# A change to a kernel

A Trainium2 kernel in raw Bass. Each change is traced through the code before it is run; then its result is given, and at the end why.

## The inputs

From the reference program:

~~~python
kernel_name = 'mk_dlrm_tower_d1_rec_r8_d11b2b'
~~~

The reference program's inputs, by name, type and shape:

~~~text
dense_ctx: float32 [512, 16]
ids: int32 [512, 32]
tbl_0: float32 [1000, 16]
tbl_1: float32 [1000, 16]
tbl_2: float32 [1250, 16]
tbl_3: float32 [125000, 16]
tbl_4: float32 [1000, 16]
tbl_5: float32 [125000, 16]
tbl_6: float32 [1250, 16]
tbl_7: float32 [125000, 16]
tbl_8: float32 [1000, 16]
tbl_9: float32 [125000, 16]
tbl_10: float32 [125000, 16]
tbl_11: float32 [125000, 16]
tbl_12: float32 [125000, 16]
tbl_13: float32 [12500, 16]
tbl_14: float32 [125000, 16]
tbl_15: float32 [1000, 16]
tbl_16: float32 [12500, 16]
tbl_17: float32 [1000, 16]
tbl_18: float32 [1000, 16]
tbl_19: float32 [1250, 16]
tbl_20: float32 [1000, 16]
tbl_21: float32 [1000, 16]
tbl_22: float32 [1250, 16]
tbl_23: float32 [1000, 16]
tbl_24: float32 [1250, 16]
tbl_25: float32 [1000, 16]
tbl_26: float32 [1250, 16]
tbl_27: float32 [12500, 16]
tbl_28: float32 [1000, 16]
tbl_29: float32 [12500, 16]
tbl_30: float32 [12500, 16]
tbl_31: float32 [12500, 16]
W_top1: float32 [208, 512]
b_top1: float32 [512]
W_top2: float32 [512, 256]
b_top2: float32 [256]
W_top3: float32 [256, 1]
L0_rec_W0: float32 [32, 32, 64]
L0_rec_W1: float32 [32, 64, 64]
L0_rec_W2: float32 [32, 64, 64]
~~~

## The kernel

This version passes the check below.

~~~python
from contextlib import ExitStack
import concourse.bass as bass
from concourse import mybir
F32 = mybir.dt.float32
I32 = mybir.dt.int32
ALU = mybir.AluOpType
ACT = mybir.ActivationFunctionType
AX = mybir.AxisListType
BATCH, FIELDS, DIM = 512, 32, 16
HID = 64
P = 128
TILES = BATCH // P
ROW = DIM * P
CH = 512
PC = 2 * CH
PAIRS = 2 * TILES
KT = FIELDS * HID // P
UNIT = 2
UNITS = KT // UNIT
DENSE = 16
TOP1, TOP2 = 512, 256
M1, M2 = TOP1 // P, TOP2 // P
A_STEP, B_STEP, B_LEFT = 2, 1, 5
L0_TILES = ((0, 1), (2,), (4, 5))
L0_HALVED = (0, 4)
L0_COLS = 6
WRAP = A_STEP * 15 + B_STEP * 7 + KT
X0ROWS = A_STEP * 15 + B_LEFT * 7 + 1
W0_COLS = A_STEP * 15 + B_STEP * 7 + L0_COLS
NU = 14
ZR = 4
PZR = 2
HOT = ((18, 20, 22, 24), (0, 26), (2,), (1,), (25,), (17, 19, 21, 23))
HP, HOT_C = 125, 10
HOT_TABLES = [t for group in HOT for t in group]
COLD = [t for t in range(FIELDS) if t not in HOT_TABLES]
EVEN_GROUPS = sum(group[0] % 2 == 0 for group in HOT)
def hot_place(t):
    return 2 * DIM * (t % 8 // 2), t // 8, t % 2
assert all(t % 2 == (n >= EVEN_GROUPS) for n, group in enumerate(HOT) for t in group)
assert all(len({hot_place(t)[0] for t in group}) == len(group) for group in HOT)
POOL_AT = {(1, 0): (), (2, 0): (3, 6)}
for _p in range(1, PAIRS):
    POOL_AT[1, _p] = (2, 5) if _p < 5 else (2, 5, 7)
    POOL_AT[2, _p] = (3, 6) if _p < 5 else (3, 5, 7)
GATHERS = {(1, 0): 6, (2, 0): 6, (1, 1): 8, (2, 1): 8, (1, 2): 8, (2, 2): 7, (1, 3): 8, (2, 3): 7, (1, 4): 6}
assert sum(GATHERS.values()) == 2 * FIELDS
TRANSPOSE_AT, DENSE_AT, MLP3_AT = 5, 4, 1
class Job:
    def __init__(self, number, layer, pair):
        self.number, self.layer, self.pair = number, layer, pair
        self.bank = number % 2
        self.units = []
class Unit:
    def __init__(self, pos, tiles, on_pool, index, contracted):
        self.pos, self.tiles, self.on_pool, self.index, self.contracted = pos, tiles, on_pool, index, contracted
def plan():
    order = [(0, 0)]
    for p in range(PAIRS):
        order.append((1, p))
        if p + 1 < PAIRS:
            order.append((0, p + 1))
        order.append((2, p))
    jobs, made, contracted = {}, {True: 0, False: 0}, 0
    for number, (layer, p) in enumerate(order):
        job = jobs[layer, p] = Job(number, layer, p)
        tiles = L0_TILES if layer == 0 else [(UNIT * u, UNIT * u + 1) for u in range(UNITS)]
        for pos, ts in enumerate(tiles):
            on_pool = layer > 0 and pos in POOL_AT[layer, p]
            contracted += 1
            job.units.append(Unit(pos, ts, on_pool, made[on_pool], contracted))
            made[on_pool] += 1
        job.end = contracted
    return jobs
JOBS = plan()
ORDER = sorted(JOBS.values(), key=lambda j: j.number)
CONTRACTED = {(u.on_pool, u.index): u.contracted for j in ORDER for u in j.units}
def slot_of(p, u):
    return (UNITS * p + u) % NU
def loads_of(p, u):
    return 16 * UNIT * ((UNITS * p + u) // NU + 1)
def program(nc, dense_ctx, ids, tables, w_top1, b_top1, w_top2, b_top2, w_top3, w0, w1, w2, out):
    ctx = ExitStack()
    with ctx:
        def sb(name, shape, dt=F32):
            return ctx.enter_context(nc.sbuf_tensor(name, shape, dt))
        def sem(name):
            return ctx.enter_context(nc.semaphore(name))
        x0_dram = nc.dram_tensor("x0_dram", (TILES, X0ROWS, ROW), F32)
        w0_a = nc.dram_tensor("w0_a", (X0ROWS, W0_COLS, HID), F32)
        w0_b = nc.dram_tensor("w0_b", (X0ROWS, W0_COLS, HID), F32)
        w_h = [nc.dram_tensor(f"w_h{n}", (HID, WRAP, HID), F32) for n in range(2)]
        idx = sb("idx", [P, TILES, FIELDS], I32)
        emb = sb("emb", [P, 2, FIELDS * DIM])
        dctx = sb("dctx", [P, TILES, DENSE])
        ident = sb("ident", [P, P])
        x0t = sb("x0t", [P, 4, P])
        left = sb("left", [P, PC])
        ring = sb("ring", [P, NU, UNIT, PC])
        z = sb("z", [P, ZR, UNIT, PC])
        pz = sb("pz", [P, PZR, UNIT, PC])
        xdup = sb("xdup", [P, 2, PC])
        xs = sb("xs", [P, 2, CH])
        zp = sb("zp", [P, 3, 2, P])
        zin = sb("zin", [P, 3, P])
        dense_t = sb("dense_t", [DENSE, P])
        h1 = sb("h1", [P, M1, P])
        h2 = sb("h2", [P, M2, P])
        yrow = sb("yrow", [1, P])
        w0s = sb("w0s", [P, L0_COLS, HID])
        wl = sb("wl", [P, 2, KT, HID])
        wt1 = sb("wt1", [P, 3, TOP1])
        wt1d = sb("wt1d", [DENSE, TOP1])
        wt2 = sb("wt2", [P, M1, TOP2])
        wt3 = sb("wt3", [P, M2])
        bt1 = sb("bt1", [P, M1])
        bt2 = sb("bt2", [P, M2])
        w0_parts = pz[:, 1, 0, 0:2 * L0_COLS * HID].rearrange("p (s t k) -> p s t k", s=2, k=HID)
        ring_flat = ring.rearrange("p s t c -> p (s t c)")
        used = 0
        def borrow(words):
            nonlocal used
            used += words
            assert used <= NU * UNIT * PC
            return ring_flat[0:HP, used - words:used]
        used += P * FIELDS
        ids_bc = ring_flat[:, 0:used].bitcast(I32).rearrange("p (b t) -> p b t", t=FIELDS)
        row_no = borrow(2 * HOT_C).bitcast(I32).rearrange("p (k c) -> p k c", k=2)
        hot_c = {t: tables[t].shape[0] // HP for t in HOT_TABLES}
        assert all(tables[t].shape[0] == HP * c and c <= HOT_C for t, c in hot_c.items())
        hot_sizes = sorted(set(hot_c.values()))
        assert len(hot_sizes) <= 2
        hot_rows = {t: borrow(c * DIM).rearrange("p (c d) -> p c d", d=DIM) for t, c in hot_c.items()}
        odd_words = sum(c for t, c in hot_c.items() if t % 2) * 2 * DIM
        hot_odd = borrow(odd_words).rearrange("p (c d) -> p c d", d=2 * DIM)
        odd_at = {}
        for t in HOT_TABLES:
            if t % 2:
                odd_at[t] = sum(hot_c[u] for u in odd_at)
        onehot = {t: borrow(c * P).rearrange("p (c b) -> p c b", b=P) for t, c in hot_c.items()}
        y_ps = ctx.enter_context(nc.psum_tensor("y_ps", [P, 2, CH], F32))
        x_ps = ctx.enter_context(nc.psum_tensor("x_ps", [P, 2, PC], F32))
        t_ps = ctx.enter_context(nc.psum_tensor("t_ps", [P, 4, P], F32))
        m_ps = ctx.enter_context(nc.psum_tensor("m_ps", [P, 4, P], F32))
        hot_ps = [m_ps[:, :, :], y_ps[:, 1, :].rearrange("p (q b) -> p q b", b=P)]
        ids_loaded = sem("ids_loaded")
        dctx_loaded = sem("dctx_loaded")
        ids_spread = sem("ids_spread")
        hot_loaded = [sem(f"hot_loaded{n}") for n in range(len(HOT))]
        hot_zeroed = sem("hot_zeroed")
        numbered = sem("numbered")
        onehot_made = sem("onehot_made")
        hot_mm = sem("hot_mm")
        hot_shifted = sem("hot_shifted")
        hot_copied = sem("hot_copied")
        hot_summed = sem("hot_summed")
        gathered = [sem(f"gathered{n}") for n in range(2)]
        x0_transposed = sem("x0_transposed")
        x0t_ready = sem("x0t_ready")
        x0_stored = sem("x0_stored")
        left_loaded = sem("left_loaded")
        unit_loaded = [sem(f"unit_loaded{n}") for n in range(NU)]
        z_made = sem("z_made")
        pz_made = sem("pz_made")
        contracted = sem("contracted")
        x_ready = sem("x_ready")
        xdup_ready = sem("xdup_ready")
        xs_ready = sem("xs_ready")
        dsum_done = sem("dsum_done")
        zin_ready = sem("zin_ready")
        h1_mm = sem("h1_mm")
        h1_ready = sem("h1_ready")
        h2_mm = sem("h2_mm")
        h2_ready = sem("h2_ready")
        y_mm = sem("y_mm")
        y_copied = sem("y_copied")
        y_stored = sem("y_stored")
        dense_transposed = sem("dense_transposed")
        dense_ready = sem("dense_ready")
        ident_zeroed = sem("ident_zeroed")
        ident_ready = sem("ident_ready")
        w0_copied = sem("w0_copied")
        w0_loaded = sem("w0_loaded")
        w0_summed = sem("w0_summed")
        w_copied = sem("w_copied")
        w_loaded = sem("w_loaded")
        wt_loaded = sem("wt_loaded")
        STORES = 3
        block = ctx.enter_context(nc.Block())
        @block.sync
        def _(sp):
            def load_left(p):
                sp.dma_start(left[:, :], bass.AP(x0_dram, (p // 2) * X0ROWS * ROW + p % 2 * PC,
                                                 [[A_STEP * ROW, 16], [B_LEFT * ROW, 8], [1, PC]])).then_inc(left_loaded, 16)
            def load_unit(p, u):
                slot = slot_of(p, u)
                for j in range(UNIT):
                    sp.dma_start(ring[:, slot, j, :],
                                 bass.AP(x0_dram, ((p // 2) * X0ROWS + UNIT * u + j) * ROW + p % 2 * PC,
                                         [[A_STEP * ROW, 16], [B_STEP * ROW, 8], [1, PC]])).then_inc(unit_loaded[slot], 16)
            sp.dma_start(idx[:, :, :], bass.AP(ids.tensor, 0, [[FIELDS, P], [P * FIELDS, TILES], [1, FIELDS]])).then_inc(ids_loaded, 16)
            sp.dma_start(ids_bc, bass.AP(ids.tensor, 0, [[0, P], [FIELDS, P], [1, FIELDS]])).then_inc(ids_spread, 16)
            for n, group in enumerate(HOT):
                for t in group:
                    sp.dma_start(hot_rows[t], tables[t].rearrange("(p c) d -> p c d", p=HP)).then_inc(hot_loaded[n], 16)
            for c in range(2):
                sp.dma_start(wt1[HID * c:HID * (c + 1), :, :], w_top1[0:3 * HID, :].rearrange("(l k) n -> k l n", l=3)).then_inc(wt_loaded, 16)
            sp.dma_start(wt1d[:, :], w_top1[3 * HID:3 * HID + DENSE, :]).then_inc(wt_loaded, 16)
            sp.dma_start(wt2[:, :, :], w_top2.rearrange("(t p) n -> p t n", p=P)).then_inc(wt_loaded, 16)
            with nc.allow_non_contiguous_dma(reason="a few hundred words, once"):
                sp.dma_start(wt3[:, :], w_top3.rearrange("(t p) o -> p (t o)", p=P)).then_inc(wt_loaded, 16)
                sp.dma_start(bt1[:, :], b_top1.rearrange("(t p) -> p t", p=P)).then_inc(wt_loaded, 16)
                sp.dma_start(bt2[:, :], b_top2.rearrange("(t p) -> p t", p=P)).then_inc(wt_loaded, 16)
            sp.dma_start(dctx[:, :, :], dense_ctx.rearrange("(t p) n -> p t n", p=P)).then_inc(dctx_loaded, 16)
            sp.wait_ge(w0_copied, 10 * 16)
            for s, w in enumerate((w0_a, w0_b)):
                sp.dma_start(w0_parts[:, s, :, :],
                             bass.AP(w, 0, [[A_STEP * (W0_COLS + 1) * HID, 16], [(B_LEFT * W0_COLS + B_STEP) * HID, 8], [1, L0_COLS * HID]])).then_inc(w0_loaded, 16)
            sp.wait_ge(w_copied, 4 * 16)
            for n in range(2):
                for up in range(2):
                    sp.dma_start(wl[HID * up:HID * (up + 1), n, :, :],
                                 bass.AP(w_h[n], 8 * A_STEP * up * HID, [[(8 * WRAP + A_STEP) * HID, 8], [(WRAP + B_STEP) * HID, 8], [1, KT * HID]])).then_inc(w_loaded, 16)
            for p in range(PAIRS):
                if p % 2 == 0:
                    sp.wait_ge(x0_stored, 16 * STORES * (p // 2 + 1))
                if p > 0:
                    sp.wait_ge(z_made, JOBS[0, p - 1].units[-1].index + 1)
                load_left(p)
                for u in range(UNITS):
                    before = UNITS * p + u - NU
                    if before >= 0:
                        old = JOBS[2, before // UNITS].units[before % UNITS]
                        if old.on_pool:
                            sp.wait_ge(pz_made, old.index + 1)
                        else:
                            sp.wait_ge(z_made, old.index + 1)
                    load_unit(p, u)
            sp.wait_ge(y_stored, 16 * TILES)
        @block.gpsimd
        def _(pool):
            pool.memset(ident[:, :], 0.0).then_inc(ident_zeroed, 1)
            pool.wait_ge(ident_zeroed, 1)
            pool.affine_select(out=ident[:, :], in_=ident[:, :], compare_op=ALU.not_equal, fill=1.0,
                               base=0, pattern=[[-1, P]], channel_multiplier=1).then_inc(ident_ready, 1)
            for k, c in enumerate(hot_sizes):
                pool.iota(row_no[:, k, 0:c], pattern=[[1, c]], base=0, channel_multiplier=c).then_inc(numbered, 1)
            def gather(tile, ts):
                for t in ts:
                    pool.indirect_dma_start(out=emb[:, tile % 2, DIM * t:DIM * (t + 1)], out_offset=None, in_=tables[t],
                                            in_offset=bass.IndirectOffsetOnAxis(ap=idx[:, tile, t:t + 1], axis=0)).then_inc(gathered[tile % 2], 16)
            pool.wait_ge(hot_zeroed, 1)
            pool.wait_ge(ids_loaded, 16)
            gather(0, COLD)
            gather(1, range(FIELDS))
            at = 0
            for p in range(PAIRS):
                for layer in (1, 2):
                    job = JOBS[layer, p]
                    for unit in job.units:
                        if not unit.on_pool:
                            continue
                        pool.wait_ge(xdup_ready, 2 * p + layer)
                        slot = slot_of(p, unit.pos)
                        pool.wait_ge(unit_loaded[slot], loads_of(p, unit.pos))
                        if unit.index >= PZR:
                            pool.wait_ge(contracted, CONTRACTED[True, unit.index - PZR])
                        pool.tensor_tensor(out=pz[:, unit.index % PZR, :, :],
                                           in0=xdup[:, layer - 1, None, :].broadcast_to([P, UNIT, PC]),
                                           in1=ring[:, slot, :, :], op=ALU.mult).then_inc(pz_made, 1)
                    for _ in range(GATHERS.get((layer, p), 0)):
                        tile, t = 2 + at // FIELDS, at % FIELDS
                        if t == 0:
                            pool.wait_ge(x0_transposed, tile - 1)
                        gather(tile, (t,))
                        at += 1
        @block.vector
        def _(dve):
            def l0(p):
                dve.wait_ge(left_loaded, 16 * (p + 1))
                for unit in JOBS[0, p].units:
                    first, n = unit.tiles[0], len(unit.tiles)
                    slot = slot_of(p, first // UNIT)
                    dve.wait_ge(unit_loaded[slot], loads_of(p, first // UNIT))
                    if unit.index >= ZR:
                        dve.wait_ge(contracted, CONTRACTED[False, unit.index - ZR])
                    dve.tensor_tensor(out=z[:, unit.index % ZR, 0:n, :], in0=left[:, None, :].broadcast_to([P, n, PC]),
                                      in1=ring[:, slot, 0:n, :], op=ALU.mult).then_inc(z_made, 1)
            def layer_units(layer, p, hooks):
                dve.wait_ge(x_ready, 2 * p + layer)
                n = 0
                for unit in JOBS[layer, p].units:
                    if unit.on_pool:
                        continue
                    slot = slot_of(p, unit.pos)
                    dve.wait_ge(unit_loaded[slot], loads_of(p, unit.pos))
                    if unit.index >= ZR:
                        dve.wait_ge(contracted, CONTRACTED[False, unit.index - ZR])
                    dve.tensor_tensor(out=z[:, unit.index % ZR, :, :],
                                      in0=x_ps[:, layer - 1, None, :].broadcast_to([P, UNIT, PC]),
                                      in1=ring[:, slot, :, :], op=ALU.mult).then_inc(z_made, 1)
                    n += 1
                    if n in hooks:
                        hooks[n]()
            def sums(layer, p):
                number = JOBS[layer, p].number
                dve.wait_ge(xs_ready, number + 1)
                dve.tensor_reduce(out=zp[:, layer, p % 2, :], in_=xs[:, number % 2, :].rearrange("p (d b) -> p b d", b=P),
                                  op=ALU.add, axis=AX.X).then_inc(dsum_done, 1)
                if p % 2 == 1:
                    dve.wait_ge(dsum_done, number + 1)
                    if p > 1:
                        dve.wait_ge(h1_mm, p // 2)
                    dve.tensor_tensor(out=zin[:, layer, :], in0=zp[:, layer, 0, :], in1=zp[:, layer, 1, :], op=ALU.add).then_inc(zin_ready, 1)
            for area in (emb[:, 0, :], hot_odd, hot_ps[0], hot_ps[1]):
                dve.memset(area, 0.0).then_inc(hot_zeroed, 1)
            dve.wait_ge(numbered, len(hot_sizes))
            dve.wait_ge(ids_spread, 16)
            for t in HOT_TABLES:
                k, c = hot_sizes.index(hot_c[t]), hot_c[t]
                dve.tensor_tensor(out=onehot[t], in0=ids_bc[0:HP, None, :, t].broadcast_to([HP, c, P]),
                                  in1=row_no[:, k, 0:c, None].broadcast_to([HP, c, P]), op=ALU.is_equal).then_inc(onehot_made, 1)
            dve.wait_ge(w0_loaded, 2 * 16)
            dve.tensor_tensor(out=w0s[:, :, :], in0=w0_parts[:, 0, :, :], in1=w0_parts[:, 1, :, :], op=ALU.add).then_inc(w0_summed, 1)
            dve.wait_ge(w0_summed, 1)
            for c in L0_HALVED:
                dve.tensor_scalar_mul(w0s[:, c, :], w0s[:, c, :], 0.5).then_inc(w0_summed, 1)
            dve.wait_ge(hot_mm, len(HOT))
            dve.wait_ge(hot_copied, 1)
            dve.tensor_tensor(out=x0t[:, :, :], in0=x0t[:, :, :], in1=hot_ps[1], op=ALU.add).then_inc(hot_summed, 1)
            dve.wait_ge(hot_summed, 1)
            dve.wait_ge(x0_transposed, 1)
            dve.tensor_tensor(out=x0t[:, :, :], in0=x0t[:, :, :], in1=t_ps[:, :, :], op=ALU.add).then_inc(x0t_ready, 1)
            l0(0)
            for p in range(PAIRS):
                layer_units(1, p, {3: lambda: sums(2, p - 1) if p else sums(0, 0)})
                if p + 1 < PAIRS:
                    l0(p + 1)
                    layer_units(2, p, {2: lambda: sums(1, p), 5: lambda: sums(0, p + 1)})
                else:
                    layer_units(2, p, {2: lambda: sums(1, p)})
                    sums(2, p)
        @block.scalar
        def _(act):
            def spread(bank, src):
                for dst, done in ((x_ps, x_ready), (xdup, xdup_ready)):
                    for c in range(2):
                        for half in range(2):
                            op = act.activation(dst[HID * half:HID * (half + 1), src, CH * c:CH * (c + 1)],
                                                y_ps[HID * c:HID * (c + 1), bank, :], ACT.Relu)
                    op.then_inc(done, 1)
            def evac(layer, p):
                job = JOBS[layer, p]
                act.wait_ge(contracted, job.end)
                if layer < 2:
                    spread(job.bank, layer)
                if job.number >= 2:
                    act.wait_ge(dsum_done, job.number - 1)
                act.activation(xs[:, job.number % 2, :], y_ps[:, job.bank, :], ACT.Relu).then_inc(xs_ready, 1)
            def store_x0(tile):
                act.wait_ge(x0t_ready, tile + 1)
                base = tile * X0ROWS * ROW
                for row in (0, FIELDS):
                    act.dma_start(bass.AP(x0_dram, base + row * ROW, [[P, P], [8 * ROW, 4], [1, P]]), x0t[:, :, :]).then_inc(x0_stored, 16)
                rest = X0ROWS - 2 * FIELDS
                act.dma_start(bass.AP(x0_dram, base + 2 * FIELDS * ROW, [[P, rest * DIM], [1, P]]), x0t[0:rest * DIM, 0, :]).then_inc(x0_stored, 16)
            def copy_x0(tile):
                act.wait_ge(x0_transposed, tile + 1)
                act.wait_ge(x0_stored, 16 * STORES * tile)
                act.activation(x0t[:, :, :], t_ps[:, :, :], ACT.Copy).then_inc(x0t_ready, 1)
            def top1(n):
                act.wait_ge(h1_mm, n)
                for m in range(M1):
                    op = act.activation(h1[:, m, :], m_ps[:, m, :], ACT.Relu, bias=bt1[:, m:m + 1])
                op.then_inc(h1_ready, 1)
            def top2(n):
                act.wait_ge(h2_mm, n)
                for m in range(M2):
                    op = act.activation(h2[:, m, :], m_ps[:, m, :], ACT.Relu, bias=bt2[:, m:m + 1])
                op.then_inc(h2_ready, 1)
            def top3(n):
                act.wait_ge(y_mm, n)
                if n > 1:
                    act.wait_ge(y_stored, 16 * (n - 1))
                act.activation(yrow[:, :], m_ps[0:1, 0, :], ACT.Copy).then_inc(y_copied, 1)
                act.wait_ge(y_copied, n)
                act.dma_start(out[P * (n - 1):P * n, :].rearrange("b o -> o b"), yrow[:, :]).then_inc(y_stored, 16)
            wrap, rest = W0_COLS - FIELDS, X0ROWS - 2 * FIELDS
            pitch = W0_COLS * HID
            for at, n in ((0, FIELDS), (FIELDS, wrap)):
                act.dma_start(bass.AP(w0_a, at * HID, [[pitch, FIELDS], [FIELDS * pitch, 2], [1, n * HID]]),
                              bass.AP(w0.tensor, 0, [[FIELDS * HID, FIELDS], [0, 2], [1, n * HID]])).then_inc(w0_copied, 16)
                act.dma_start(bass.AP(w0_a, 2 * FIELDS * pitch + at * HID, [[pitch, rest], [1, n * HID]]),
                              bass.AP(w0.tensor, 0, [[FIELDS * HID, rest], [1, n * HID]])).then_inc(w0_copied, 16)
                for row, m in ((0, FIELDS), (FIELDS, FIELDS), (2 * FIELDS, rest)):
                    act.dma_start(bass.AP(w0_b, row * pitch + at * HID, [[pitch, m], [HID, n], [1, HID]]),
                                  bass.AP(w0.tensor, 0, [[HID, m], [FIELDS * HID, n], [1, HID]])).then_inc(w0_copied, 16)
            for n, w in enumerate((w1, w2)):
                for at, rows in ((0, FIELDS), (FIELDS, WRAP - FIELDS)):
                    act.dma_start(bass.AP(w_h[n], at * HID, [[WRAP * HID, HID], [HID, rows], [1, HID]]),
                                  bass.AP(w.tensor, 0, [[HID, HID], [HID * HID, rows], [1, HID]])).then_inc(w_copied, 16)
            act.wait_ge(hot_zeroed, 2)
            for n, group in enumerate(HOT):
                act.wait_ge(hot_loaded[n], 16 * len(group))
                for t in group:
                    if t % 2:
                        act.activation(hot_odd[:, odd_at[t]:odd_at[t] + hot_c[t], DIM:2 * DIM], hot_rows[t], ACT.Copy).then_inc(hot_shifted, 1)
            act.wait_ge(hot_mm, EVEN_GROUPS)
            act.activation(x0t[:, :, :], hot_ps[0], ACT.Copy).then_inc(hot_copied, 1)
            store_x0(0)
            act.wait_ge(wt_loaded, 7 * 16)
            evac(0, 0)
            for p in range(PAIRS):
                t = p // 2
                evac(1, p)
                if p % 2 == 0 and t > 0:
                    top1(t)
                if p % 2 == 1 and t > 0:
                    top2(t)
                if p + 1 < PAIRS:
                    evac(0, p + 1)
                if p % 2 == 1 and t > 0:
                    top3(t)
                if p % 2 == 0 and t + 1 < TILES:
                    copy_x0(t + 1)
                    store_x0(t + 1)
                evac(2, p)
                if p % 2 == 0:
                    act.wait_ge(dense_transposed, t + 1)
                    if t > 0:
                        act.wait_ge(h1_mm, t)
                    act.activation(dense_t[:, :], m_ps[0:DENSE, 1, :], ACT.Copy).then_inc(dense_ready, 1)
            top1(TILES)
            top2(TILES)
            top3(TILES)
        @block.tensor
        def _(pe):
            def tile_mms(bank, weights, products, start, stop):
                for c in range(2):
                    op = pe.matmul(y_ps[HID * c:HID * (c + 1), bank, :], weights, products[:, CH * c:CH * (c + 1)],
                                   start=start, stop=stop)
                return op
            def keep_warm(n):
                for _ in range(n):
                    pe.matmul(x_ps[:, 0, 0:CH], wl[:, 1, 0:2, :].rearrange("p t k -> p (t k)"), wl[:, 0, 0:CH // HID, :], start=True, stop=True)
            def transposes(tile):
                pe.wait_ge(gathered[tile % 2], 16 * (len(COLD) if tile == 0 else FIELDS * (tile // 2 + 1) - (FIELDS - len(COLD)) * (tile % 2 == 0)))
                pe.wait_ge(x0t_ready, tile)
                for q in range(4):
                    op = pe.transpose(t_ps[:, q, :], emb[:, tile % 2, P * q:P * (q + 1)], ident[:, :])
                op.then_inc(x0_transposed, 1)
            def job(layer, p, middle={}):
                j = JOBS[layer, p]
                if j.number >= 2:
                    pe.wait_ge(xs_ready, j.number - 1)
                for unit in j.units:
                    if unit.pos in middle:
                        middle[unit.pos]()
                    if unit.on_pool:
                        pe.wait_ge(pz_made, unit.index + 1)
                        src = pz[:, unit.index % PZR, :, :]
                    else:
                        pe.wait_ge(z_made, unit.index + 1)
                        src = z[:, unit.index % ZR, :, :]
                    for k, c in enumerate(unit.tiles):
                        weights = w0s[:, c, :] if layer == 0 else wl[:, layer - 1, c, :]
                        op = tile_mms(j.bank, weights, src[:, k, :], unit.pos == 0 and k == 0,
                                      unit is j.units[-1] and k == len(unit.tiles) - 1)
                    op.then_inc(contracted, 1)
            def mlp1_begin(n):
                pe.wait_ge(y_copied, n - 1)
                pe.wait_ge(zin_ready, 3 * n - 1)
                pe.wait_ge(dense_ready, n)
                for m in range(M1):
                    cols = slice(P * m, P * (m + 1))
                    pe.matmul(m_ps[:, m, :], wt1d[:, cols], dense_t[:, :], start=m == 0, stop=False, skip_group_check=True)
                    for lay in range(2):
                        pe.matmul(m_ps[:, m, :], wt1[:, lay, cols], zin[:, lay, :], start=False, stop=False, skip_group_check=True)
            def mlp1_end(n):
                pe.wait_ge(zin_ready, 3 * n)
                for m in range(M1):
                    op = pe.matmul(m_ps[:, m, :], wt1[:, 2, P * m:P * (m + 1)], zin[:, 2, :], start=False, stop=True, skip_group_check=True)
                op.then_inc(h1_mm, 1)
            def mlp1(n):
                pe.wait_ge(zin_ready, 3 * n)
                pe.wait_ge(dense_ready, n)
                for m in range(M1):
                    cols = slice(P * m, P * (m + 1))
                    for lay in range(3):
                        pe.matmul(m_ps[:, m, :], wt1[:, lay, cols], zin[:, lay, :], start=lay == 0, stop=False)
                    op = pe.matmul(m_ps[:, m, :], wt1d[:, cols], dense_t[:, :], start=False, stop=True)
                op.then_inc(h1_mm, 1)
            def mlp2(n, dense):
                pe.wait_ge(h1_ready, n)
                pe.wait_ge(dense_ready, dense)
                for m in range(M2):
                    for t in range(M1):
                        op = pe.matmul(m_ps[:, m, :], wt2[:, t, P * m:P * (m + 1)], h1[:, t, :], start=t == 0, stop=t == M1 - 1)
                op.then_inc(h2_mm, 1)
            def mlp3(n):
                pe.wait_ge(h2_ready, n)
                for t in range(M2):
                    op = pe.matmul(m_ps[0:1, 0, :], wt3[:, t:t + 1], h2[:, t, :], start=t == 0, stop=t == M2 - 1)
                op.then_inc(y_mm, 1)
            def dense(t):
                pe.wait_ge(dctx_loaded, 16)
                if t > 0:
                    pe.wait_ge(h1_ready, t)
                pe.transpose(m_ps[0:DENSE, 1, :], dctx[:, t, :], ident[:, :]).then_inc(dense_transposed, 1)
            pe.wait_ge(ident_ready, 1)
            pe.wait_ge(hot_zeroed, 4)
            done = odd = 0
            for n, group in enumerate(HOT):
                done += len(group)
                odd += sum(t % 2 for t in group)
                pe.wait_ge(hot_loaded[n], 16 * len(group))
                if odd:
                    pe.wait_ge(hot_shifted, odd)
                pe.wait_ge(onehot_made, done)
                for c in range(HOT_C):
                    for t in group:
                        if c < hot_c[t]:
                            row, q, upper = hot_place(t)
                            rows = hot_odd[:, odd_at[t] + c, :] if upper else hot_rows[t][:, c, :]
                            width = 2 * DIM if upper else DIM
                            op = pe.matmul(hot_ps[upper][row:row + width, q, :], rows, onehot[t][:, c, :], start=c == 0, stop=c == hot_c[t] - 1)
                op.then_inc(hot_mm, 1)
            pe.wait_ge(w_loaded, 4 * 16)
            transposes(0)
            keep_warm(6)
            pe.wait_ge(w0_summed, 1 + len(L0_HALVED))
            job(0, 0)
            pe.wait_ge(wt_loaded, 7 * 16)
            for p in range(PAIRS):
                t = p // 2
                if p % 2 == 0:
                    job(1, p)
                    if t > 0:
                        mlp1(t)
                    job(0, p + 1)
                    job(2, p, {TRANSPOSE_AT: lambda: transposes(t + 1)} if t + 1 < TILES else {})
                else:
                    job(1, p, {DENSE_AT: lambda: dense(t)})
                    if t > 0:
                        mlp2(t, t + 1)
                    if p + 1 < PAIRS:
                        job(0, p + 1)
                    job(2, p, {MLP3_AT: lambda: mlp3(t)} if t > 0 else {})
            mlp1_begin(TILES)
            mlp1_end(TILES)
            keep_warm(1)
            mlp2(TILES, TILES)
            mlp3(TILES)
def kernel(**inputs):
    import numpy as np
    import concourse.bacc as bacc
    from concourse.bass_utils import run_bass_kernel_spmd
    nc = bacc.Bacc("TRN2", target_bir_lowering=False, num_devices=1, dynamic_dma_scratch_size=8192)
    arrays, args = {}, {}
    for name, value in inputs.items():
        a = np.ascontiguousarray(value)
        arrays[f"in_{name}"] = a
        args[name] = nc.dram_tensor(f"in_{name}", a.shape, mybir.dt.from_np(a.dtype), kind="ExternalInput").ap()
    out = nc.dram_tensor("out_0", (BATCH, 1), F32, kind="ExternalOutput").ap()
    program(nc, args["dense_ctx"], args["ids"], [args[f"tbl_{t}"] for t in range(FIELDS)],
            args["W_top1"], args["b_top1"], args["W_top2"], args["b_top2"], args["W_top3"],
            args["L0_rec_W0"], args["L0_rec_W1"], args["L0_rec_W2"], out)
    return run_bass_kernel_spmd(nc, [arrays], core_ids=[0]).results[0]["out_0"]
~~~

## The check

Each version is built for the chip and then run in the instruction-level simulator with its race detector on. The run must end, and the outputs must be finite and agree with the reference within bounds. A version can fail by a data race, a semaphore race, a deadlock, NaN or inf, wrong values, a read of memory that it has not written, or a refusal by the build. The simulator fills memory that was never written with NaN and refuses most reads of bytes that still belong to an earlier tile.

## Change 1, to the kernel above

~~~diff
--- before.py
+++ after.py
@@ -21,12 +21,13 @@
 TOP1, TOP2 = 512, 256
 M1, M2 = TOP1 // P, TOP2 // P
 A_STEP, B_STEP, B_LEFT = 2, 1, 5
-L0_TILES = ((0, 1), (2,), (4, 5))
+L0_TILES = ((0, 1), (4, 5), (2,))
 L0_HALVED = (0, 4)
 L0_COLS = 6
 WRAP = A_STEP * 15 + B_STEP * 7 + KT
 X0ROWS = A_STEP * 15 + B_LEFT * 7 + 1
 W0_COLS = A_STEP * 15 + B_STEP * 7 + L0_COLS
+LOAD_ORDER = (0, 2, 1, 3, 4, 5, 6, 7)
 NU = 14
 ZR = 4
 PZR = 2
@@ -91,6 +92,7 @@
         w0_b = nc.dram_tensor("w0_b", (X0ROWS, W0_COLS, HID), F32)
         w_h = [nc.dram_tensor(f"w_h{n}", (HID, WRAP, HID), F32) for n in range(2)]
         idx = sb("idx", [P, TILES, FIELDS], I32)
+        idsf = sb("idsf", [P, FIELDS])
         emb = sb("emb", [P, 2, FIELDS * DIM])
         dctx = sb("dctx", [P, TILES, DENSE])
         ident = sb("ident", [P, P])
@@ -123,9 +125,8 @@
             used += words
             assert used <= NU * UNIT * PC
             return ring_flat[0:HP, used - words:used]
-        used += P * FIELDS
-        ids_bc = ring_flat[:, 0:used].bitcast(I32).rearrange("p (b t) -> p b t", t=FIELDS)
         row_no = borrow(2 * HOT_C).bitcast(I32).rearrange("p (k c) -> p k c", k=2)
+        row_f = borrow(2 * HOT_C).rearrange("p (k c) -> p k c", k=2)
         hot_c = {t: tables[t].shape[0] // HP for t in HOT_TABLES}
         assert all(tables[t].shape[0] == HP * c and c <= HOT_C for t, c in hot_c.items())
         hot_sizes = sorted(set(hot_c.values()))
@@ -142,10 +143,14 @@
         x_ps = ctx.enter_context(nc.psum_tensor("x_ps", [P, 2, PC], F32))
         t_ps = ctx.enter_context(nc.psum_tensor("t_ps", [P, 4, P], F32))
         m_ps = ctx.enter_context(nc.psum_tensor("m_ps", [P, 4, P], F32))
+        ids_ps = x_ps.rearrange("p s c -> p (s c)")
         hot_ps = [m_ps[:, :, :], y_ps[:, 1, :].rearrange("p (q b) -> p q b", b=P)]
         ids_loaded = sem("ids_loaded")
         dctx_loaded = sem("dctx_loaded")
+        ids0_loaded = sem("ids0_loaded")
+        idsf_ready = sem("idsf_ready")
         ids_spread = sem("ids_spread")
+        row_ready = sem("row_ready")
         hot_loaded = [sem(f"hot_loaded{n}") for n in range(len(HOT))]
         hot_zeroed = sem("hot_zeroed")
         numbered = sem("numbered")
@@ -182,8 +187,8 @@
         w0_copied = sem("w0_copied")
         w0_loaded = sem("w0_loaded")
         w0_summed = sem("w0_summed")
-        w_copied = sem("w_copied")
-        w_loaded = sem("w_loaded")
+        w_copied = [sem(f"w_copied{n}") for n in range(2)]
+        w_loaded = [sem(f"w_loaded{n}") for n in range(2)]
         wt_loaded = sem("wt_loaded")
         STORES = 3
         block = ctx.enter_context(nc.Block())
@@ -198,36 +203,37 @@
                     sp.dma_start(ring[:, slot, j, :],
                                  bass.AP(x0_dram, ((p // 2) * X0ROWS + UNIT * u + j) * ROW + p % 2 * PC,
                                          [[A_STEP * ROW, 16], [B_STEP * ROW, 8], [1, PC]])).then_inc(unit_loaded[slot], 16)
-            sp.dma_start(idx[:, :, :], bass.AP(ids.tensor, 0, [[FIELDS, P], [P * FIELDS, TILES], [1, FIELDS]])).then_inc(ids_loaded, 16)
-            sp.dma_start(ids_bc, bass.AP(ids.tensor, 0, [[0, P], [FIELDS, P], [1, FIELDS]])).then_inc(ids_spread, 16)
+            def load_weights(n):
+                sp.wait_ge(w_copied[n], 2 * 16)
+                for up in range(2):
+                    sp.dma_start(wl[HID * up:HID * (up + 1), n, :, :],
+                                 bass.AP(w_h[n], 8 * A_STEP * up * HID, [[(8 * WRAP + A_STEP) * HID, 8], [(WRAP + B_STEP) * HID, 8], [1, KT * HID]])).then_inc(w_loaded[n], 16)
+            def load_top():
+                for c in range(2):
+                    sp.dma_start(wt1[HID * c:HID * (c + 1), :, :], w_top1[0:3 * HID, :].rearrange("(l k) n -> k l n", l=3)).then_inc(wt_loaded, 16)
+                sp.dma_start(wt1d[:, :], w_top1[3 * HID:3 * HID + DENSE, :]).then_inc(wt_loaded, 16)
+                sp.dma_start(wt2[:, :, :], w_top2.rearrange("(t p) n -> p t n", p=P)).then_inc(wt_loaded, 16)
+                with nc.allow_non_contiguous_dma(reason="a few hundred words, once"):
+                    sp.dma_start(wt3[:, :], w_top3.rearrange("(t p) o -> p (t o)", p=P)).then_inc(wt_loaded, 16)
+                    sp.dma_start(bt1[:, :], b_top1.rearrange("(t p) -> p t", p=P)).then_inc(wt_loaded, 16)
+                    sp.dma_start(bt2[:, :], b_top2.rearrange("(t p) -> p t", p=P)).then_inc(wt_loaded, 16)
+            sp.dma_start(idx[:, 0, :], ids[0:P, :]).then_inc(ids0_loaded, 16)
             for n, group in enumerate(HOT):
                 for t in group:
                     sp.dma_start(hot_rows[t], tables[t].rearrange("(p c) d -> p c d", p=HP)).then_inc(hot_loaded[n], 16)
-            for c in range(2):
-                sp.dma_start(wt1[HID * c:HID * (c + 1), :, :], w_top1[0:3 * HID, :].rearrange("(l k) n -> k l n", l=3)).then_inc(wt_loaded, 16)
-            sp.dma_start(wt1d[:, :], w_top1[3 * HID:3 * HID + DENSE, :]).then_inc(wt_loaded, 16)
-            sp.dma_start(wt2[:, :, :], w_top2.rearrange("(t p) n -> p t n", p=P)).then_inc(wt_loaded, 16)
-            with nc.allow_non_contiguous_dma(reason="a few hundred words, once"):
-                sp.dma_start(wt3[:, :], w_top3.rearrange("(t p) o -> p (t o)", p=P)).then_inc(wt_loaded, 16)
-                sp.dma_start(bt1[:, :], b_top1.rearrange("(t p) -> p t", p=P)).then_inc(wt_loaded, 16)
-                sp.dma_start(bt2[:, :], b_top2.rearrange("(t p) -> p t", p=P)).then_inc(wt_loaded, 16)
-            sp.dma_start(dctx[:, :, :], dense_ctx.rearrange("(t p) n -> p t n", p=P)).then_inc(dctx_loaded, 16)
+                if n == 0:
+                    sp.dma_start(idx[:, 1:TILES, :], ids[P:BATCH, :].rearrange("(t p) f -> p t f", p=P)).then_inc(ids_loaded, 16)
             sp.wait_ge(w0_copied, 10 * 16)
             for s, w in enumerate((w0_a, w0_b)):
                 sp.dma_start(w0_parts[:, s, :, :],
                              bass.AP(w, 0, [[A_STEP * (W0_COLS + 1) * HID, 16], [(B_LEFT * W0_COLS + B_STEP) * HID, 8], [1, L0_COLS * HID]])).then_inc(w0_loaded, 16)
-            sp.wait_ge(w_copied, 4 * 16)
-            for n in range(2):
-                for up in range(2):
-                    sp.dma_start(wl[HID * up:HID * (up + 1), n, :, :],
-                                 bass.AP(w_h[n], 8 * A_STEP * up * HID, [[(8 * WRAP + A_STEP) * HID, 8], [(WRAP + B_STEP) * HID, 8], [1, KT * HID]])).then_inc(w_loaded, 16)
             for p in range(PAIRS):
                 if p % 2 == 0:
                     sp.wait_ge(x0_stored, 16 * STORES * (p // 2 + 1))
                 if p > 0:
                     sp.wait_ge(z_made, JOBS[0, p - 1].units[-1].index + 1)
                 load_left(p)
-                for u in range(UNITS):
+                for n, u in enumerate(LOAD_ORDER):
                     before = UNITS * p + u - NU
                     if before >= 0:
                         old = JOBS[2, before // UNITS].units[before % UNITS]
@@ -236,6 +242,13 @@
                         else:
                             sp.wait_ge(z_made, old.index + 1)
                     load_unit(p, u)
+                    if p == 0 and n == 2:
+                        load_weights(0)
+                if p == 0:
+                    load_weights(1)
+                    sp.dma_start(dctx[:, :, :], dense_ctx.rearrange("(t p) n -> p t n", p=P)).then_inc(dctx_loaded, 16)
+                if p == 1:
+                    load_top()
             sp.wait_ge(y_stored, 16 * TILES)
         @block.gpsimd
         def _(pool):
@@ -250,8 +263,9 @@
                     pool.indirect_dma_start(out=emb[:, tile % 2, DIM * t:DIM * (t + 1)], out_offset=None, in_=tables[t],
                                             in_offset=bass.IndirectOffsetOnAxis(ap=idx[:, tile, t:t + 1], axis=0)).then_inc(gathered[tile % 2], 16)
             pool.wait_ge(hot_zeroed, 1)
+            pool.wait_ge(ids0_loaded, 16)
+            gather(0, COLD)
             pool.wait_ge(ids_loaded, 16)
-            gather(0, COLD)
             gather(1, range(FIELDS))
             at = 0
             for p in range(PAIRS):
@@ -314,23 +328,35 @@
                     dve.tensor_tensor(out=zin[:, layer, :], in0=zp[:, layer, 0, :], in1=zp[:, layer, 1, :], op=ALU.add).then_inc(zin_ready, 1)
             for area in (emb[:, 0, :], hot_odd, hot_ps[0], hot_ps[1]):
                 dve.memset(area, 0.0).then_inc(hot_zeroed, 1)
+            dve.wait_ge(ids0_loaded, 16)
+            dve.tensor_copy(out=idsf[:, :], in_=idx[:, 0, :]).then_inc(idsf_ready, 1)
             dve.wait_ge(numbered, len(hot_sizes))
-            dve.wait_ge(ids_spread, 16)
-            for t in HOT_TABLES:
-                k, c = hot_sizes.index(hot_c[t]), hot_c[t]
-                dve.tensor_tensor(out=onehot[t], in0=ids_bc[0:HP, None, :, t].broadcast_to([HP, c, P]),
-                                  in1=row_no[:, k, 0:c, None].broadcast_to([HP, c, P]), op=ALU.is_equal).then_inc(onehot_made, 1)
-            dve.wait_ge(w0_loaded, 2 * 16)
-            dve.tensor_tensor(out=w0s[:, :, :], in0=w0_parts[:, 0, :, :], in1=w0_parts[:, 1, :, :], op=ALU.add).then_inc(w0_summed, 1)
-            dve.wait_ge(w0_summed, 1)
-            for c in L0_HALVED:
-                dve.tensor_scalar_mul(w0s[:, c, :], w0s[:, c, :], 0.5).then_inc(w0_summed, 1)
+            for k, c in enumerate(hot_sizes):
+                dve.tensor_copy(out=row_f[:, k, 0:c], in_=row_no[:, k, 0:c]).then_inc(row_ready, 1)
+            dve.wait_ge(row_ready, len(hot_sizes))
+            for n, group in enumerate(HOT):
+                for t in group:
+                    at, k, c = HOT_TABLES.index(t), hot_sizes.index(hot_c[t]), hot_c[t]
+                    dve.wait_ge(ids_spread, at // 4 + 1)
+                    dve.tensor_tensor(out=onehot[t], in0=ids_ps[0:HP, None, P * at:P * (at + 1)].broadcast_to([HP, c, P]),
+                                      in1=row_f[:, k, 0:c, None].broadcast_to([HP, c, P]), op=ALU.is_equal).then_inc(onehot_made, 1)
+                dve.wait_ge(hot_loaded[n], 16 * len(group))
+                for t in group:
+                    if t % 2:
+                        dve.tensor_copy(out=hot_odd[:, odd_at[t]:odd_at[t] + hot_c[t], DIM:2 * DIM], in_=hot_rows[t]).then_inc(hot_shifted, 1)
+            dve.wait_ge(hot_mm, EVEN_GROUPS)
+            dve.tensor_copy(out=x0t[:, :, :], in_=hot_ps[0]).then_inc(hot_copied, 1)
             dve.wait_ge(hot_mm, len(HOT))
             dve.wait_ge(hot_copied, 1)
             dve.tensor_tensor(out=x0t[:, :, :], in0=x0t[:, :, :], in1=hot_ps[1], op=ALU.add).then_inc(hot_summed, 1)
             dve.wait_ge(hot_summed, 1)
             dve.wait_ge(x0_transposed, 1)
             dve.tensor_tensor(out=x0t[:, :, :], in0=x0t[:, :, :], in1=t_ps[:, :, :], op=ALU.add).then_inc(x0t_ready, 1)
+            dve.wait_ge(w0_loaded, 2 * 16)
+            dve.tensor_tensor(out=w0s[:, :, :], in0=w0_parts[:, 0, :, :], in1=w0_parts[:, 1, :, :], op=ALU.add).then_inc(w0_summed, 1)
+            dve.wait_ge(w0_summed, 1)
+            for c in L0_HALVED:
+                dve.tensor_scalar_mul(w0s[:, c, :], w0s[:, c, :], 0.5).then_inc(w0_summed, 1)
             l0(0)
             for p in range(PAIRS):
                 layer_units(1, p, {3: lambda: sums(2, p - 1) if p else sums(0, 0)})
@@ -370,6 +396,8 @@
                 act.activation(x0t[:, :, :], t_ps[:, :, :], ACT.Copy).then_inc(x0t_ready, 1)
             def top1(n):
                 act.wait_ge(h1_mm, n)
+                if n == 1:
+                    act.wait_ge(wt_loaded, 7 * 16)
                 for m in range(M1):
                     op = act.activation(h1[:, m, :], m_ps[:, m, :], ACT.Relu, bias=bt1[:, m:m + 1])
                 op.then_inc(h1_ready, 1)
@@ -395,20 +423,13 @@
                 for row, m in ((0, FIELDS), (FIELDS, FIELDS), (2 * FIELDS, rest)):
                     act.dma_start(bass.AP(w0_b, row * pitch + at * HID, [[pitch, m], [HID, n], [1, HID]]),
                                   bass.AP(w0.tensor, 0, [[HID, m], [FIELDS * HID, n], [1, HID]])).then_inc(w0_copied, 16)
-            for n, w in enumerate((w1, w2)):
+            def copy_weights(n):
                 for at, rows in ((0, FIELDS), (FIELDS, WRAP - FIELDS)):
                     act.dma_start(bass.AP(w_h[n], at * HID, [[WRAP * HID, HID], [HID, rows], [1, HID]]),
-                                  bass.AP(w.tensor, 0, [[HID, HID], [HID * HID, rows], [1, HID]])).then_inc(w_copied, 16)
-            act.wait_ge(hot_zeroed, 2)
-            for n, group in enumerate(HOT):
-                act.wait_ge(hot_loaded[n], 16 * len(group))
-                for t in group:
-                    if t % 2:
-                        act.activation(hot_odd[:, odd_at[t]:odd_at[t] + hot_c[t], DIM:2 * DIM], hot_rows[t], ACT.Copy).then_inc(hot_shifted, 1)
-            act.wait_ge(hot_mm, EVEN_GROUPS)
-            act.activation(x0t[:, :, :], hot_ps[0], ACT.Copy).then_inc(hot_copied, 1)
+                                  bass.AP((w1, w2)[n].tensor, 0, [[HID, HID], [HID * HID, rows], [1, HID]])).then_inc(w_copied[n], 16)
+            copy_weights(0)
             store_x0(0)
-            act.wait_ge(wt_loaded, 7 * 16)
+            copy_weights(1)
             evac(0, 0)
             for p in range(PAIRS):
                 t = p // 2
@@ -442,7 +463,7 @@
                 return op
             def keep_warm(n):
                 for _ in range(n):
-                    pe.matmul(x_ps[:, 0, 0:CH], wl[:, 1, 0:2, :].rearrange("p t k -> p (t k)"), wl[:, 0, 0:CH // HID, :], start=True, stop=True)
+                    pe.matmul(x_ps[:, 0, 0:CH], ident[:, :], emb[:, 0, :], start=True, stop=True)
             def transposes(tile):
                 pe.wait_ge(gathered[tile % 2], 16 * (len(COLD) if tile == 0 else FIELDS * (tile // 2 + 1) - (FIELDS - len(COLD)) * (tile % 2 == 0)))
                 pe.wait_ge(x0t_ready, tile)
@@ -456,6 +477,8 @@
                 for unit in j.units:
                     if unit.pos in middle:
                         middle[unit.pos]()
+                    if layer == 2 and p == 0 and unit.pos == 0:
+                        pe.wait_ge(w_loaded[1], 2 * 16)
                     if unit.on_pool:
                         pe.wait_ge(pz_made, unit.index + 1)
                         src = pz[:, unit.index % PZR, :, :]
@@ -484,6 +507,8 @@
             def mlp1(n):
                 pe.wait_ge(zin_ready, 3 * n)
                 pe.wait_ge(dense_ready, n)
+                if n == 1:
+                    pe.wait_ge(wt_loaded, 7 * 16)
                 for m in range(M1):
                     cols = slice(P * m, P * (m + 1))
                     for lay in range(3):
@@ -508,6 +533,11 @@
                     pe.wait_ge(h1_ready, t)
                 pe.transpose(m_ps[0:DENSE, 1, :], dctx[:, t, :], ident[:, :]).then_inc(dense_transposed, 1)
             pe.wait_ge(ident_ready, 1)
+            pe.wait_ge(idsf_ready, 1)
+            for at, t in enumerate(HOT_TABLES):
+                op = pe.matmul(ids_ps[:, P * at:P * (at + 1)], idsf[:, t:t + 1].broadcast_to([P, P]), ident[:, :], start=True, stop=True)
+                if at % 4 == 3 or t == HOT_TABLES[-1]:
+                    op.then_inc(ids_spread, 1)
             pe.wait_ge(hot_zeroed, 4)
             done = odd = 0
             for n, group in enumerate(HOT):
@@ -525,12 +555,11 @@
                             width = 2 * DIM if upper else DIM
                             op = pe.matmul(hot_ps[upper][row:row + width, q, :], rows, onehot[t][:, c, :], start=c == 0, stop=c == hot_c[t] - 1)
                 op.then_inc(hot_mm, 1)
-            pe.wait_ge(w_loaded, 4 * 16)
             transposes(0)
             keep_warm(6)
             pe.wait_ge(w0_summed, 1 + len(L0_HALVED))
             job(0, 0)
-            pe.wait_ge(wt_loaded, 7 * 16)
+            pe.wait_ge(w_loaded[0], 2 * 16)
             for p in range(PAIRS):
                 t = p // 2
                 if p % 2 == 0:
~~~

### Trace

1. Hunks in order.
   - `L0_TILES` is reordered, so layer 0 visits tiles 0-1, 4-5, 2. `LOAD_ORDER` is added.
   - New `idsf` [128,32] F32. `ids_bc` leaves the ring overlay and `row_f` enters it.
   - `ids_ps` is a view of `x_ps` (4 banks). New semaphores are `ids0_loaded`, `idsf_ready` and `row_ready`; `ids_spread` is now incremented by PE. `w_copied` and `w_loaded` become pairs.
   - SP: the `idx` load is split. The weight, top and `dctx` loads move into the pair loop.
   - Pool: `gather(0, COLD)` waits on `ids0_loaded` only.
   - DVE: makes `idsf`, `row_f`, the one-hots, the odd shifts and the first `x0t` copy. The `w0s` work moves later.
   - ACT: `copy_weights`, the removed shifts, and a `wt_loaded` wait in `top1`.
   - PE: `keep_warm` reads `ident` and `emb[:, 0, :]`. The id-spreading matmuls are new, and the waits for weights move.

2. Does the layer 0 reorder break slots? `l0` uses `first // UNIT`: 0, 2, 1. At p=0 these are slots 0, 2, 1; at p=1 slots 8, 10, 9; at p=7 slots (56+0, +2, +1)%14 = 0, 2, 1. SP loads in the same order. Reuse at p=2 waits for `JOBS[2,0]` units 4 (u=2) and then 3 (u=1). Both are made before `l0(2)`, which follows `layer_units(1,1)`. At p=1 only u=6 and 7 wait, for units 0 and 1 of `JOBS[2,0]`. At p=7, `before` is 42+u, which is pair 5, already behind. The reload of `left` waits for the last unit's index, still the last of three. No cycle forms.

3. Are the id matmuls right? `HOT_TABLES` has 4+2+1+1+1+4 = 13 entries, so columns reach 1664 of 2048. Each output is 128 columns inside one bank (at 0-3 bank 0, 4-7 bank 1, 8-11 bank 2, 12 bank 3). With the stationary operand `idsf[:, t]` repeated and `ident` moving, every output row n-th column is `idsf[n, t]`, the value a one-hot needs. Increments fall at 3, 7, 11 and 12, four in all, and DVE waits for `at // 4 + 1` = 1..4. PE has therefore left a bank before DVE reads it. The comparison has one PSUM input and one SBUF input, both F32 with matching values. `idx[:, 0, :]` is loaded under `ids0_loaded` before the copy, `row_no` under `numbered`, and `row_f` under `row_ready` = `len(hot_sizes)`. Legal and ordered.

4. Do the odd shifts race the `hot_odd` memset, now that ACT's `hot_zeroed` wait is gone? The memset precedes the `idsf` copy on DVE. That copy's increment is needed by PE, and PE's `ids_spread` is needed by DVE before any shift. ScalarE/VectorE queues are strict FIFO per the Trainium skill (PSUM page), so the memset is behind that chain. PE waits for `hot_shifted` = the number of odd tables so far, and DVE emits them after each group's one-hots. Group 0 has no odd table, group 3 needs 1, group 4 needs 2, group 5 needs 6. DVE's group n never waits for `hot_mm`, so there is no deadlock.

5. Banks in the first `x0t` copy: `hot_mm >= EVEN_GROUPS` = 3 finishes `m_ps`. PE then writes `y_ps` bank 1 while DVE reads `m_ps`, a different bank. The add waits for `hot_mm` 6 and `hot_copied` 1. Each later add has its wait, and `x0t_ready` becomes 1 for `store_x0(0)`. SP's ring loads wait for `x0_stored` 48, behind all overlay reads. This holds.

6. Weights: `load_weights(0)` waits for `w_copied[0]` 32, issued by ACT before `store_x0(0)`. `load_weights(1)` waits for copies issued before `evac(0,0)`. PE waits for `w_loaded[0]` 32 before layer 1 and `w_loaded[1]` 32 at layer 2, p=0, pos 0. `wt_loaded` 112 is awaited in `mlp1(1)` and `top1(1)`, the first readers, so later users follow. `dctx` is still guarded by `dctx_loaded`. `w0s` is guarded by `w0_summed` 3; `w0_parts` sits in `pz`, which Pool first writes after `xdup_ready`, itself behind job (0,0). All close.

7. `keep_warm` now reads `emb[:, 0, :]`, all 512 columns, with `ident`. Who wrote them? The memset plus tile 0's gathers; `transposes(0)` waited for the gathers, so the bytes are written. Its output is `x_ps` bank 0. DVE's reads of it ended before the `onehot_made` 13 that PE awaited. The write side closes.

8. Who writes `emb[:, 0, :]` next? Pool, for tile 2, since `tile % 2` = 0. Its guard is `if t == 0: pool.wait_ge(x0_transposed, tile - 1)`, which is `x0_transposed >= 1`. That increment sits on the last transpose, `op.then_inc(x0_transposed, 1)`, and `keep_warm(6)` is issued after it: `transposes(0)` then `keep_warm(6)`. Value 1 therefore covers the four transposes but none of the six matmuls.

9. Does another wait delay Pool? `POOL_AT[1, 0]` is `()`, so the unit loop for (1,0) has no `xdup_ready` wait. `GATHERS[1, 0]` = 6, so at = 0..5 gives tile 2, t 0..5, writing `emb[:, 0, 0:96]`. Before it Pool waited for `hot_zeroed`, `ids0_loaded` and `ids_loaded` only, and `gather(1, ...)` has no wait of its own. `POOL_AT[2, 0]` first brings an `xdup_ready` wait, after these six gathers. Nothing PE signals after `keep_warm` is awaited by Pool. The 32 gathers of tile 1 may take long, but elapsed time is no ordering. In the old text `keep_warm` read `wl`, which is not rewritten, so the guard was enough then.

10. The last `keep_warm(1)` reads `emb[:, 0, :]` after all of tile 2's gathers were awaited in `transposes(2)`; that one is safe.

11. Weighing: id spreading, shifts, weights and load order are all closed by named waits. The remaining fault is the PE read of `emb[:, 0, :]` in `keep_warm(6)` against tile 2's first six gather writes. It is unordered in the program on every schedule, and no value in the outputs depends on it, since `x_ps` bank 0 is overwritten later. The forecast is that the race detector reports it.

Verdict before the run: it fails with a data race (chance of passing: 7 in 100).

### Result

The version failed with a data race.

~~~text
RaceCondition: Single-core race (core 0)
WRITE(emb) without proper synchronization with prior op READ(emb) which is PE instruction #137, but this WRITE is only synchronized with PE instructions through #131. The current op is SDMA packets on SWDGE queue 0 (qPoolDynamic) engines 0,1,2,3,4,5,6,7,8,9,10,11,12,13,14,15 (#51 on engine 0).
Prior Instruction I-1755 :  PE Matmult out=[dt.float32@x_ps_set:[[2048, 128], [1, 512]]] in=[dt.float32@emb_set:[[1024, 128], [1, 512]], dt.float32@ident_set:[[128, 128], [1, 128]]] start_tensor_calc=True stop_tensor_calc=True tile_size=(128, 128) tile_position=(0, 0) 
Current Instruction I-450 :  PL DMACopy out=[dt.float32@emb_set:[[1024, 128], [1, 16]]] in=[dt.float32@in_tbl_0_set:[[16, 1000], [1, 16]], dt.int32@idx_set+64:[[128, 128], [1, 1]], R[Pool_last_index_448]] queue=qPoolDynamic mode=Copy oob_is_err=True cce_op=AluOpType.bypass single_packet=False ant_dge_precooked=False  update:S[gathered0]+=16
~~~

## Trying a fix

Step 8 of the trace found this fault. PE instruction #137 is a `keep_warm(6)` read of `emb[:, 0, :]`; the write from `in_tbl_0` at `idx_set+64` is tile 2's first gather, ordered only through #131, where `x0_transposed` likely rises. Reading the constant `ident` removes the conflict.

~~~diff
--- before.py
+++ after.py
@@ -464,5 +464,5 @@
             def keep_warm(n):
                 for _ in range(n):
-                    pe.matmul(x_ps[:, 0, 0:CH], ident[:, :], emb[:, 0, :], start=True, stop=True)
+                    pe.matmul(x_ps[:, 0, 0:CH], ident[:, :], ident[:, None, :].broadcast_to([P, CH // P, P]), start=True, stop=True)
             def transposes(tile):
                 pe.wait_ge(gathered[tile % 2], 16 * (len(COLD) if tile == 0 else FIELDS * (tile // 2 + 1) - (FIELDS - len(COLD)) * (tile % 2 == 0)))
~~~

`ident` is written only before `ident_ready`, which PE awaits, and never again, so both `keep_warm` calls read stable, written bytes. Tile 2's gathers then need only the transposes to be finished. The moving operand still has 4 * 128 = 512 columns and the output stays in one bank. The new risks are the zero-step dimension on the moving side and a later fault that the early stop hid; the other waits appear closed, so passing is likely. Chance of passing: 88 in 100.

The patched version passed the check.

The pass confirms that the `emb` report is gone, that the build accepts the zero-step moving operand, and that no later fault was hidden in the simulator (the patched version was not run on a chip). The patch cures the fault: both `keep_warm` calls now read only `ident`. It adds no wait, and gives up only `emb` as the filler's operand, which no result needed. No other place needs mending.

## Why change 1 failed

An increment on one PE instruction does not cover the PE instructions issued after it. The rule comes from the message and the code. Before the change `keep_warm` read `wl`, loaded before it and never rewritten, so the guard on the transposes was enough. On a chip the late bytes could only alter warm-up results in `x_ps`, which are overwritten before use, so by the code no output would be harmed (not run).

The trace in hindsight. The forecast was right. Step 8 and the course of the six gathers in step 9 decided it, and both hold. Step 1 has a false "only": `gather(0, COLD)` also stands behind Pool's wait for `hot_zeroed`. Two sentences of step 9 are too wide. Its list of waits leaves out `ident_zeroed`, which Pool itself raises. "Nothing PE signals after `keep_warm` is awaited by Pool" is true only up to the six gathers; later Pool waits for `contracted` and for `x0_transposed` 2. Neither orders the six writes after the filler. Step 2 has a false detail: at p=7 "`before` is 42+u, which is pair 5". For u=6 and 7 it is 48 and 49, which is pair 6, units 0 and 1; both were made in `layer_units(2, 6, ...)`, before `layer_units(1, 7, ...)`, so no fault follows. The patched version, which changes only `keep_warm`, supports the closures of steps 2 to 6 in the simulator.

To carry over. When a filler matmul gets a new operand, find the next writer of that buffer and check that some wait before the write depends on the filler or on an instruction ordered after it, directly or through another engine. A wait that depends only on the last real reader in front of the filler is not enough.
